# A change to a kernel

A Trainium2 kernel in Tile for eight cores. Each change is traced through the code before it is run; then its result is given, and at the end why.

## The inputs

From the reference program:

~~~python
kernel_name = 'mk_cond_seq_d2_seqx_r2_2882f8'
~~~

The reference program's inputs, by name, type and shape, before any split over the cores:

~~~text
x: bfloat16 [2, 2048, 512]
cond_1024: bfloat16 [2, 512]
L0_cond_w_scale: bfloat16 [512, 512]
L0_cond_w_offset: bfloat16 [512, 512]
L0_cond_wq: bfloat16 [512, 512]
L0_cond_wk: bfloat16 [512, 512]
L0_cond_wv: bfloat16 [512, 512]
L0_cond_wo: bfloat16 [512, 512]
L0_cond_mlp_ln_scale: bfloat16 [512]
L0_cond_w1: bfloat16 [512, 2048]
L0_cond_w2: bfloat16 [2048, 512]
L1_cond_attention_weights: bfloat16 [512, 16]
L1_cond_temperature: bfloat16 [1, 1, 16]
L1_cond_values: bfloat16 [512, 16, 64]
L1_cond_operator: bfloat16 [1024, 512]
L1_cond_ff1: bfloat16 [1024, 512]
L1_cond_ff1_bias: bfloat16 [1, 1, 512]
L1_cond_ff2: bfloat16 [512, 512]
L1_cond_ff2_bias: bfloat16 [1, 1, 512]
L1_cond_ln_gamma: bfloat16 [512]
L1_cond_ln_beta: bfloat16 [512]
~~~

## The kernel

This version passes the check below. Parts that the changes do not touch are left out, as marked.

~~~python
import numpy as np
import concourse.bass as bass
from concourse import mybir
dt = mybir.dt
F32, F16, BF16, I32 = dt.float32, dt.float16, dt.bfloat16, dt.int32
AF = mybir.ActivationFunctionType
ALU = mybir.AluOpType
AX = mybir.AxisListType
PSUM = bass.MemoryType.PSUM
GROUPS = [list(range(8))]
DELTA = 70.0
QSCALE = float(1.0 / np.sqrt(512.0))
GELU_C = float(np.sqrt(2.0 / np.pi))
def input_shard_spec():
    b = ("core_a",)
    h = ("core_b", "hbm")
    return {
        "x": (b, None, None),
        "cond_1024": (b, None),
        "L0_cond_wq": (None, h),
        "L0_cond_wk": (None, h),
        "L0_cond_wv": (None, h),
        "L1_cond_operator": (("core_a", "core_b", "hbm"), None),
    }
def _tables():
    f16 = np.float16
    inv = 10000.0 ** (-np.arange(0, 32, 2, dtype=np.float64) / 32)
    pos = (np.arange(4)[:, None, None] * 128 + np.arange(4)[None, :, None] * 512
           + np.arange(128)[None, None, :]).reshape(-1)
    grid = inv[:, None] * pos[None, :].astype(np.float64)
    cos = np.tile(np.repeat(np.cos(grid), 2, axis=0), (4, 1))
    sin = np.tile(np.repeat(np.sin(grid), 2, axis=0), (4, 1))
    cs = np.stack([cos, sin], axis=1).astype(f16)
    ident = np.eye(128, dtype=f16)
# ... lines 35 to 44 left out
    for h in range(16):
        sel[h, 64 * h:64 * h + 64] = 1.0
    percore = np.zeros((8, 128, 512 + 16), np.float32)
    for r in range(8):
        percore[r, :, :512] = (r % 4) * 512 + 1 + np.arange(512)
        for s in range(8):
            same = s // 4 == r // 4
            percore[r, :, 512 + s] = 1.0 if same and s < r else 0.0
            percore[r, :, 520 + s] = 0.0 if same else -3.0e38
    return cs, c16, sel, percore
class Window:
    def __init__(self, start, end, steps):
        self.start, self.end, self.steps, self.pos = start, end, steps, 0
    def emit(self, hs):
        n = len(self.steps)
        if hs >= self.end:
            due = n
        elif hs < self.start:
            due = 0
        else:
            due = min(n, int(np.ceil(n * (hs + 1 - self.start) / (self.end - self.start))))
        while self.pos < due:
            self.pos += 1
            self.steps[self.pos - 1]()
def kernel(tc, ins, outs):
    nc = tc.nc
    out = outs[0]
    V, S, G, T, SY = nc.vector, nc.scalar, nc.gpsimd, nc.tensor, nc.sync
    cs_t, c16, sel, percore = _tables()
    cs_d, c16_d = nc.inline_tensor(cs_t, "cs_t"), nc.inline_tensor(c16, "c16_t")
    sel_d, pc_d = nc.inline_tensor(sel, "sel_t"), nc.inline_tensor(percore, "pc_t")
    with (
        tc.sbuf_pool(name="w", bufs=1) as wp,
        tc.sbuf_pool(name="act", bufs=1) as ap,
        tc.sbuf_pool(name="tmp", bufs=2) as tp,
        tc.sbuf_pool(name="pt", bufs=3) as ptp,
        tc.tile_pool(name="ps_s", bufs=2, space=PSUM) as pss,
        tc.tile_pool(name="ps_y", bufs=1, space=PSUM) as psy,
        tc.tile_pool(name="ps_m", bufs=2, space=PSUM) as psm,
    ):
        def mps(dtype=F32):
            return psm.tile([128, 512], dtype, tag="m", name="m_ps")
        xr = ins["x"][0].rearrange("(r c p) d -> c p r d", r=4, c=4, p=128)
        xall = ap.tile([128, 4, 4, 512], BF16, name="xall", tag="xt")
        xt = [xall[:, tb] for tb in range(4)]
        for tb in range(4):
            SY.dma_start(out=xt[tb], in_=xr[tb])
        condT = wp.tile([128, 4], BF16, name="condT")
        S.dma_start(out=condT[:], in_=ins["cond_1024"][0].rearrange("(t p) -> p t", p=128))
        wso = wp.tile([128, 8, 512], BF16, name="wso", tag="wso")
        S.dma_start(out=wso[:, 0:4, :], in_=ins["L0_cond_w_scale"].rearrange("(t p) n -> p t n", p=128))
        S.dma_start(out=wso[:, 4:8, :], in_=ins["L0_cond_w_offset"].rearrange("(t p) n -> p t n", p=128))
        wqkv = wp.tile([128, 4, 384], BF16, name="wqkv", tag="wqkv")
        for i, n in enumerate(("k", "q", "v")):
            S.dma_start(out=wqkv[:, :, 128 * i:128 * i + 128],
                        in_=ins["L0_cond_w" + n].rearrange("(t p) n -> p t n", p=128))
        c16s = wp.tile([128, 1024], F16, name="c16s")
        G.dma_start(out=c16s[:], in_=c16_d[:])
        ident, rot, tri = c16s[:, 0:128], c16s[:, 128:256], c16s[:, 256:512]
        ind = c16s[0:4, 512:1024]
        css = wp.tile([128, 2, 2048], F16, name="css", tag="cs")
        for tb in range(4):
            G.dma_start(out=css[:, :, 512 * tb:512 * tb + 512], in_=cs_d[:, :, 512 * tb:512 * tb + 512])
        def loadw(ap_, shape, name, tag=None):
            t = wp.tile(shape, BF16, name=name, **({"tag": tag} if tag else {}))
            SY.dma_start(out=t[:], in_=ap_.rearrange("(t p) n -> p t n", p=128))
            return t
        def small_loads():
            d = {}
            pid = SY.partition_id()
            d["xo"] = ap.tile([128, 4, 512], BF16, name="xo")
            SY.dma_start(out=d["xo"][:], in_=ins["x"][0, bass.ds((pid % 4) * 512, 512), :]
                         .rearrange("(t p) d -> p t d", p=128))
            d["wo"] = loadw(ins["L0_cond_wo"], [128, 4, 512], "wo")
            d["w1"] = loadw(ins["L0_cond_w1"], [128, 4, 2048], "w1", "w1")
            d["w2"] = loadw(ins["L0_cond_w2"], [128, 16, 512], "w2", "w2")
            d["aw"] = loadw(ins["L1_cond_attention_weights"], [128, 4, 16], "aw")
            d["val"] = loadw(ins["L1_cond_values"].rearrange("d h k -> d (h k)"), [128, 4, 1024], "val", "cs")
            d["ff1"] = loadw(ins["L1_cond_ff1"], [128, 8, 512], "ff1", "wso")
            d["ff2"] = loadw(ins["L1_cond_ff2"], [128, 4, 512], "ff2")
            d["pcs"] = wp.tile([128, 528], F32, name="pcs")
            SY.dma_start(out=d["pcs"][:], in_=pc_d[bass.ds(pid, 1)].rearrange("a p f -> (a p) f"))
            d["sels"] = wp.tile([16, 1024], F16, name="sels")
            SY.dma_start(out=d["sels"][:], in_=sel_d[:])
            def colvec(ap1, n, name):
                t = wp.tile([128, n], BF16, name=name)
                SY.dma_start(out=t[:], in_=ap1.rearrange("(t p) -> p t", p=128))
                f = wp.tile([128, n], F32, name=name + "f")
                G.tensor_copy(out=f[:], in_=t[:])
                return f
            d["lnsc"] = colvec(ins["L0_cond_mlp_ln_scale"], 4, "lnsc")
            d["f1b"] = colvec(ins["L1_cond_ff1_bias"][0, 0], 4, "f1b")
            tmpb = wp.tile([16, 1], BF16, name="tmpb")
            SY.dma_start(out=tmpb[:], in_=ins["L1_cond_temperature"][0, 0].rearrange("(p o) -> p o", o=1))
            d["tempf"] = wp.tile([16, 1], F32, name="tempf")
            G.tensor_copy(out=d["tempf"][:], in_=tmpb[:])
            rows = wp.tile([128, 3, 512], BF16, name="rows", tag="wqkv")
            def rowvec(ap1, i):
                SY.dma_start(out=rows[:, i, :], in_=ap1.rearrange("(o n) -> o n", o=1).broadcast_to([128, 512]))
                return rows[:, i, :]
            d["f2b"] = rowvec(ins["L1_cond_ff2_bias"][0, 0], 0)
            d["gam"] = rowvec(ins["L1_cond_ln_gamma"], 1)
            d["bet"] = rowvec(ins["L1_cond_ln_beta"], 2)
            d["opT"] = wp.tile([128, 4, 128], BF16, name="opT")
            SY.dma_start_transpose(out=d["opT"][:], in_=ins["L1_cond_operator"][:, :])
            return d
        ones = wp.tile([128, 32], BF16, name="ones")
        V.memset(ones[:], 1.0)
        eps6 = wp.tile([128, 1], F32, name="eps6")
        V.memset(eps6[:], 1e-6)
        kp = ap.tile([128, 2, 2048], F16, name="kp", tag="kp")
        for hh in range(2):
            G.memset(kp[64 * hh + 32:64 * hh + 33, :, :], 1.0)
        qp = [ap.tile([128, 2, 512], F16, name=f"qp{j}", tag=f"qp{j}") for j in range(4)]
        ysend = [ap.tile([128, 8, 128], F16, name=f"ysend{j}") for j in range(2)] * 2
        yrecv = [ap.tile([128, 8, 128], F16, name=f"yrecv{j}") for j in range(4)]
        k16 = ap.tile([128, 2048], F16, name="k16")
        q16 = ap.tile([128, 2048], F16, name="q16")
        v16 = ap.tile([128, 16, 128], BF16, name="v16")
        def rsqrt_newton(dst, var, n, eps, its=2):
            v = tp.tile([128, n], F32, name="nw_v")
            i = tp.tile([128, n], I32, name="nw_i")
            a = tp.tile([128, n], F32, name="nw_a")
            V.tensor_scalar(v[:], var, eps, None, op0=ALU.add)
            V.tensor_single_scalar(i[:], v[:].bitcast(I32), 1, op=ALU.logical_shift_right)
            V.tensor_scalar(dst.bitcast(I32), i[:], -1, 1597463007, op0=ALU.mult, op1=ALU.add)
            for _ in range(its):
                V.tensor_tensor(out=a[:], in0=dst, in1=dst, op=ALU.mult)
                V.tensor_tensor(out=a[:], in0=a[:], in1=v[:], op=ALU.mult)
                V.tensor_scalar(a[:], a[:], -0.5, 1.5, op0=ALU.mult, op1=ALU.add)
                V.tensor_tensor(out=dst, in0=dst, in1=a[:], op=ALU.mult)
        xn, xnT = {}, {}
        def ln_dve_stats(tb):
            st = tp.tile([128, 4, 6], F32, name="st")
            mv = tp.tile([128, 4, 2], F32, name="mv")
            rstd = tp.tile([128, 4], F32, name="rstd")
            def stat(t):
                V.bn_stats(out=st[:, t, :], in_=xt[tb][:, t, :])
                V.bn_aggr(out=mv[:, t, :], in_=st[:, t, :])
            def fin():
                rsqrt_newton(rstd[:], mv[:, :, 1], 4, 1e-5)
                xn[tb] = tp.tile([128, 4, 512], F16, name="xn", tag="g4")
            def apply(t):
                V.tensor_scalar(xn[tb][:, t, :], xt[tb][:, t, :], mv[:, t, 0:1], rstd[:, t:t + 1],
                                op0=ALU.subtract, op1=ALU.mult)
            return ([lambda t=t: stat(t) for t in range(4)] + [fin]
                    + [lambda t=t: apply(t) for t in range(4)])
        def ln_act_stats(tb):
            sx = tp.tile([128, 4], F32, name="sx")
            sxx = tp.tile([128, 4], F32, name="sxx")
            mean = tp.tile([128, 4], F32, name="mean")
            m2 = tp.tile([128, 4], F32, name="m2")
            var = tp.tile([128, 4], F32, name="var")
            rstd = tp.tile([128, 4], F32, name="rstd")
            nmr = tp.tile([128, 4], F32, name="nmr")
            for t in range(4):
                junk = tp.tile([128, 512], BF16, name="junk", tag="h2")
                S.activation(junk[:], xt[tb][:, t, :], AF.Copy, accum_out=sx[:, t:t + 1])
                S.activation(junk[:], xt[tb][:, t, :], AF.Square, accum_out=sxx[:, t:t + 1])
            V.tensor_scalar(mean[:], sx[:], 1.0 / 512, None, op0=ALU.mult)
            V.tensor_tensor(out=m2[:], in0=mean[:], in1=mean[:], op=ALU.mult)
            V.scalar_tensor_tensor(out=var[:], in0=sxx[:], scalar=1.0 / 512, in1=m2[:], op0=ALU.mult, op1=ALU.subtract)
            rsqrt_newton(rstd[:], var[:], 4, 1e-5)
            V.scalar_tensor_tensor(out=nmr[:], in0=mean[:], scalar=-1.0, in1=rstd[:], op0=ALU.mult, op1=ALU.mult)
            xn[tb] = tp.tile([128, 4, 512], F16, name="xn", tag="g4")
            for t in range(4):
                S.activation(xn[tb][:, t, :], xt[tb][:, t, :], AF.Identity, scale=rstd[:, t:t + 1], bias=nmr[:, t:t + 1])
        def xbar(tb):
            xnT[tb] = tp.tile([128, 4, 512], F16, name="xnT")
            for t in range(4):
                SY.dma_start_transpose(out=xnT[tb][:, :, 128 * t:128 * t + 128], in_=xn[tb][:, t, :])
        for f in ln_dve_stats(0):
            f()
        xnT[0] = tp.tile([128, 4, 512], F16, name="xnT")
        for d in range(4):
            tps = mps(F16)
            for t in range(4):
                T.transpose(tps[:, 128 * t:128 * t + 128], xn[0][:, t, 128 * d:128 * d + 128], ident)
            if d % 2:
                V.tensor_copy(out=xnT[0][:, d, :], in_=tps[:])
            else:
                S.copy(xnT[0][:, d, :], tps[:])
        so_ps = mps()
        for i in range(2):
            for m in range(4):
                for k in range(4):
                    T.matmul(so_ps[:, 4 * i + m:4 * i + m + 1], lhsT=wso[:, 4 * i + k, 128 * m:128 * m + 128],
                             rhs=condT[:, k:k + 1], start=(k == 0), stop=(k == 3))
        so = wp.tile([128, 8], F32, name="so")
        V.tensor_copy(out=so[:], in_=so_ps[:, 0:8])
        off16 = wp.tile([128, 4, 1], F16, name="off16")
        V.tensor_copy(out=off16[:, :, 0], in_=so_ps[:, 4:8])
        w16 = wp.tile([128, 4, 384], F16, name="w16")
# ... lines 238 to 244 left out
        for k in range(4):
            T.matmul(ob_ps[:, 0:128], lhsT=off16[:, k, :].broadcast_to([128, 128]), rhs=wqkv[:, k, 256:384],
                     start=(k == 0), stop=(k == 3))
        ob = wp.tile([128, 2], F32, name="ob")
        V.tensor_copy(out=ob[:, 0:1], in_=ob_ps[:, 128:129])
        V.tensor_scalar(ob[:, 1:2], ob_ps[:, 129:130], QSCALE, None, op0=ALU.mult)
        obv = wp.tile([128, 128], F32, name="obv")
        V.tensor_copy(out=obv[:], in_=ob_ps[:, 0:128])
        def qkv(tb, early=False):
            blk = slice(512 * tb, 512 * tb + 512)
            raw = {}
            st = []
            def proj(i):
                ps = mps()
                for k in range(4):
                    T.matmul(ps[:], lhsT=w16[:, k, 128 * i:128 * i + 128], rhs=xnT[tb][:, k, :],
                             start=(k == 0), stop=(k == 3))
                raw[i] = tp.tile([128, 512], F16, name="raw", tag="u0")
                if early:
                    S.activation(raw[i][:], ps[:], AF.Identity, scale=QSCALE if i else 1.0, bias=ob[:, i:i + 1])
                else:
                    V.tensor_scalar(raw[i][:], ps[:], QSCALE if i else 1.0, ob[:, i:i + 1], op0=ALU.mult, op1=ALU.add)
            def rope(i):
                ps = mps()
                T.matmul(ps[:], lhsT=rot, rhs=raw[i][:], start=True, stop=True)
                t1 = tp.tile([128, 512], F16, name="t1", tag="u1")
                t2 = tp.tile([128, 512], F16, name="t2", tag="u2")
                (V if early else G).tensor_tensor(out=t1[:], in0=raw[i][:], in1=css[:, 0, blk], op=ALU.mult)
                V.tensor_tensor(out=t2[:], in0=ps[:], in1=css[:, 1, blk], op=ALU.mult)
                dst = q16 if i else k16
                V.tensor_tensor(out=dst[:, blk], in0=t1[:], in1=t2[:], op=ALU.add)
            def pad(i, h):
                hh, p = h % 2, h // 2
                if i:
                    G.tensor_copy(out=qp[tb][64 * hh:64 * hh + 32, p, :], in_=q16[32 * h:32 * h + 32, blk])
                else:
                    G.tensor_copy(out=kp[64 * hh:64 * hh + 32, p, blk], in_=k16[32 * h:32 * h + 32, blk])
            vps = {}
            def vproj(t0):
                if t0 == 0:
                    vps[0] = mps()
                for t in (t0, t0 + 1):
                    for k in range(4):
                        T.matmul(vps[0][:, 128 * t:128 * t + 128], lhsT=xnT[tb][:, k, 128 * t:128 * t + 128],
                                 rhs=w16[:, k, 256:384], start=(k == 0), stop=(k == 3))
            def vout():
                V.tensor_tensor(out=v16[:, 4 * tb:4 * tb + 4, :], in0=vps[0][:].rearrange("p (a b) -> p a b", a=4),
                                in1=obv[:].rearrange("p (o b) -> p o b", o=1).broadcast_to([128, 4, 128]), op=ALU.add)
            st = [lambda: proj(0), lambda: proj(1), lambda: rope(0), lambda: rope(1)]
            st += [lambda h=h: pad(0, h) for h in range(4)]
            st += [lambda: vproj(0), lambda: vproj(2), vout]
            st += [lambda h=h: pad(1, h) for h in range(4)]
            return st
        def rowmax(j):
            mx = tp.tile([128, 4, 4], F32, name="mx")
            cn = tp.tile([128, 4, 4], F16, name="cn")
            def one(r, h):
                ps = mps()
                hs = slice(32 * h, 32 * h + 32)
                T.matmul(ps[:], lhsT=q16[hs, 512 * j + 128 * r:512 * j + 128 * r + 128], rhs=k16[hs, 0:512],
                         start=True, stop=True)
                V.reduce_max(mx[:, r, h:h + 1], ps[:], axis=AX.X)
            def fin():
                V.tensor_scalar(cn[:], mx[:], -1.0, -DELTA, op0=ALU.mult, op1=ALU.add)
                ps = mps()
                for r in range(4):
                    T.matmul(ps[0:4, 128 * r:128 * r + 128], lhsT=cn[:, r, :], rhs=ident, start=True, stop=True)
                crow = tp.tile([4, 512], F16, name="crow", tag="h2T")
                V.tensor_copy(out=crow[:], in_=ps[0:4, :])
                for h in range(4):
                    hh, p = h % 2, h // 2
                    SY.dma_start(out=qp[j][64 * hh + 32:64 * hh + 33, p, :], in_=crow[h:h + 1, :])
            return [lambda r=r, h=h: one(r, h) for r in range(4) for h in range(4)] + [fin]
        for f in qkv(0, early=True):
            f()
        ln_act_stats(1)
        xbar(1)
        for f in rowmax(0):
            f()
        pts, ysum = {}, {}
        def scores(j, kt, p):
            if p == 0:
                pts[j, kt] = ptp.tile([128, 4, 512], BF16, name="pt")
            ps = pss.tile([128, 1024], F32, tag="s", name="s_ps")
            for hh in range(2):
                T.matmul(ps[:, 512 * hh:512 * hh + 512], lhsT=kp[64 * hh:64 * hh + 33, p, 128 * kt:128 * kt + 128],
                         rhs=qp[j][64 * hh:64 * hh + 33, p, :], start=True, stop=True)
            S.activation(pts[j, kt][:, 2 * p:2 * p + 2, :].rearrange("p a b -> p (a b)"), ps[:], AF.Exp)
        def pv(j, kt, which):
            if kt == 0 and which == 0:
                ysum[j] = (psy.tile([128, 512], F32, name="y_ps"), psy.tile([128, 512], F32, name="z_ps"))
            acc = ysum[j][which]
            for h in range(4):
                T.matmul(acc[32 * h:32 * h + 32, :], lhsT=(ones[:] if which else v16[:, kt, 32 * h:32 * h + 32]),
                         rhs=pts[j, kt][:, h, :], start=(kt == 0), stop=(kt == 15), tile_position=(0, 32 * h))
        gb = (V.partition_id() // 4) * 4
        st_ = {}
        def send(j):
            y_ps, z_ps = ysum[j]
            rs = tp.tile([128, 512], F32, name="rs", tag="rs")
            V.reciprocal(out=rs[:], in_=z_ps[:])
            V.tensor_tensor(out=ysend[j][:, bass.ds(gb, 4), :], in0=y_ps[:].rearrange("p (a b) -> p a b", a=4),
                            in1=rs[:].rearrange("p (a b) -> p a b", a=4), op=ALU.mult)
            inc = cc.remote_dma_broadcast_einops(yrecv[j][:], ysend[j][:], remote_sem=cc.sems[j],
                                                 rearrange="R p S f -> S p R f")
            cc.wait_inc(cc.sems[j], inc, acquire=[yrecv[j][:]])
        x2 = ap.tile([128, 4, 512], F32, name="x2", tag="x2")
        x2b = ap.tile([128, 4, 512], BF16, name="x2b")
        x2T = ap.tile([128, 4, 512], BF16, name="x2T")
        att = ap.tile([16, 512], F32, name="att")
        def mlp(j, last):
            L = {}
            def s_wo():
                yT = tp.tile([128, 4, 128], F16, name="yT", tag="yT")
                V.tensor_copy(out=yT[:], in_=yrecv[j][:, bass.ds(gb, 4), :])
                ps = mps()
                for g in range(4):
                    T.matmul(ps[:], lhsT=yT[:, g, :], rhs=D["wo"][:, g, :], start=(g == 0), stop=(g == 3))
                L["x1"] = tp.tile([128, 512], F32, name="x1", tag="x1")
                V.tensor_tensor(out=L["x1"][:], in0=ps[:], in1=D["xo"][:, j, :], op=ALU.add)
            def s_ln():
                x1 = L["x1"]
                st2 = tp.tile([128, 6], F32, name="st2")
                mv2 = tp.tile([128, 2], F32, name="mv2")
                V.bn_stats(out=st2[:], in_=x1[:])
                V.bn_aggr(out=mv2[:], in_=st2[:])
                rstd2 = tp.tile([128, 1], F32, name="rstd2")
                rsqrt_newton(rstd2[:], mv2[:, 1:2], 1, 1e-5)
                L["h2"] = tp.tile([128, 512], F16, name="h2", tag="h2")
                V.tensor_scalar(L["h2"][:], x1[:], mv2[:, 0:1], rstd2[:], op0=ALU.subtract, op1=ALU.mult)
            def s_tr():
                tps = mps(F16)
                for d in range(4):
                    T.transpose(tps[:, 128 * d:128 * d + 128], L["h2"][:, 128 * d:128 * d + 128], ident)
                L["h2T"] = tp.tile([128, 4, 128], F16, name="h2T", tag="h2T")
                for d in range(4):
                    V.tensor_scalar(L["h2T"][:, d, :], tps[:, 128 * d:128 * d + 128], D["lnsc"][:, d:d + 1], None,
                                    op0=ALU.mult)
                L["gT"] = tp.tile([128, 16, 128], BF16, name="gT", tag="g4")
            def s_w1(f4, half):
                if half == 0:
                    L["u"] = mps()
                ps = L["u"]
                for f in (2 * half, 2 * half + 1):
                    for d in range(4):
                        T.matmul(ps[:, 128 * f:128 * f + 128],
                                 lhsT=D["w1"][:, d, 128 * (4 * f4 + f):128 * (4 * f4 + f) + 128],
                                 rhs=L["h2T"][:, d, :], start=(d == 0), stop=(d == 3))
                if half == 0:
                    return
                dst = L["gT"][:, 4 * f4:4 * f4 + 4, :].rearrange("p a b -> p (a b)")
                if last:
                    S.activation(dst, ps[:], AF.Gelu_apprx_tanh)
                    return
                ub = tp.tile([128, 512], F16, name="ub", tag="u0")
                sq = tp.tile([128, 512], F16, name="sq", tag="u1")
                th = tp.tile([128, 512], F16, name="th", tag="u2")
                V.tensor_copy(out=ub[:], in_=ps[:])
                V.tensor_tensor(out=sq[:], in0=ub[:], in1=ub[:], op=ALU.mult)
                V.tensor_scalar(sq[:], sq[:], 0.044715, 1.0, op0=ALU.mult, op1=ALU.add)
                V.tensor_tensor(out=sq[:], in0=sq[:], in1=ub[:], op=ALU.mult)
                S.activation(th[:], sq[:], AF.Tanh, scale=GELU_C)
                V.tensor_scalar(th[:], th[:], 1.0, None, op0=ALU.add)
                V.tensor_tensor(out=dst, in0=th[:], in1=ub[:], op=ALU.mult)
            def s_w2(f4):
                if f4 == 0:
                    L["o"] = mps()
                for f in range(4 * f4, 4 * f4 + 4):
                    T.matmul(L["o"][:], lhsT=L["gT"][:, f, :], rhs=D["w2"][:, f, :], start=(f == 0), stop=(f == 15))
            def s_x2():
                V.scalar_tensor_tensor(out=x2[:, j, :], in0=L["o"][:], scalar=1.0 if last else 0.5, in1=L["x1"][:],
                                       op0=ALU.mult, op1=ALU.add)
                (S.copy if last else G.tensor_copy)(x2b[:, j, :], x2[:, j, :])
            def s_x2t():
                tps = mps(BF16)
                for d in range(4):
                    T.transpose(tps[:, 128 * d:128 * d + 128], x2b[:, j, 128 * d:128 * d + 128], identb[:])
                V.tensor_copy(out=x2T[:, :, 128 * j:128 * j + 128], in_=tps[:].rearrange("p (a b) -> p a b", a=4))
            def s_cum():
                ps = mps()
                for d in range(4):
                    o = ps[:, 128 * d:128 * d + 128]
                    for i in range(j + 1):
                        T.matmul(o, lhsT=x2b[:, i, 128 * d:128 * d + 128],
                                 rhs=tri[:, 0:128] if i == j else tri[:, 128:256], start=(i == 0), stop=(i == j))
                L["cx"] = tp.tile([128, 4, 128], BF16, name="cx", tag="yT")
                cxf = L["cx"][:].rearrange("p a b -> p (a b)")
                (S.copy if last else V.tensor_copy)(cxf, ps[:])
            def s_val(m0):
                ps = mps()
                for m in range(4):
                    for d in range(4):
                        T.matmul(ps[:, 128 * m:128 * m + 128],
                                 lhsT=D["val"][:, d, 128 * (m0 + m):128 * (m0 + m) + 128],
                                 rhs=L["cx"][:, d, :], start=(d == 0), stop=(d == 3))
                dst = cum[m0 // 4][:, :, 128 * j:128 * j + 128]
                src = ps[:].rearrange("p (a b) -> p a b", a=4)
                if last and m0:
                    S.copy(dst, src)
                else:
                    V.tensor_copy(out=dst, in_=src)
            def s_att():
                ps = mps()
                for d in range(4):
                    T.matmul(ps[0:16, 0:128], lhsT=D["aw"][:, d, :], rhs=x2T[:, d, 128 * j:128 * j + 128],
                             start=(d == 0), stop=(d == 3))
                V.tensor_copy(out=att[:, 128 * j:128 * j + 128], in_=ps[0:16, 0:128])
            steps = [s_wo, s_ln, s_tr]
            for f4 in range(4):
                steps += [lambda f4=f4: s_w1(f4, 0), lambda f4=f4: s_w1(f4, 1)]
                if last and f4:
                    steps.append(lambda f4=f4: s_w2(f4 - 1))
            steps += [lambda: s_w2(3)] if last else [lambda f4=f4: s_w2(f4) for f4 in range(4)]
            steps += [s_x2, s_cum, s_x2t, lambda: s_val(0), lambda: s_val(4), s_att]
            return steps
        identb = wp.tile([128, 128], BF16, name="identb")
        G.tensor_copy(out=identb[:], in_=ident)
        cumt = ap.tile([128, 8, 512], F32, name="cumt", tag="xt")
        cum = [cumt[:, 0:4], cumt[:, 4:8]]
# ... lines 464 to 466 left out
        stats = ap.tile([128, 8, 16], F32, name="stats")
        wof = ap.tile([128, 8, 512], BF16, name="wof")
        wofm = tp.tile([128, 512], BF16, name="wofm", tag="u0")
        f1c = wp.tile([128, 4], F16, name="f1c")
        f1cT = wp.tile([4, 128], F16, name="f1cT")
        def fuse_w(part):
            ps = mps()
            if part == 0:
                for k in range(4):
                    T.matmul(ps[:], lhsT=D["opT"][:, k, :], rhs=D["ff1"][:, 4 + k, :], start=(k == 0), stop=(k == 3))
                V.tensor_copy(out=wofm[:], in_=ps[:])
            else:
                for m in range(4):
                    for k in range(4):
                        T.matmul(ps[:, m:m + 1], lhsT=D["ff1"][:, 4 + k, 128 * m:128 * m + 128],
                                 rhs=condT[:, k:k + 1], start=(k == 0), stop=(k == 3))
                V.tensor_tensor(out=f1c[:], in0=ps[:, 0:4], in1=D["f1b"][:], op=ALU.add)
                T.matmul(ps[0:4, 128:256], lhsT=f1c[:], rhs=ident, start=True, stop=True)
                V.tensor_copy(out=f1cT[:], in_=ps[0:4, 128:256])
        windows = [
            Window(0, 3, ln_dve_stats(2) + [lambda: xbar(2)]),
            Window(0, 6, qkv(1)),
            Window(4, 11, ln_dve_stats(3) + [lambda: xbar(3)]),
            Window(7, 14, qkv(2)),
            Window(15, 22, qkv(3)),
            Window(16, 28, rowmax(1)),
        ]
        for hs in range(128):
            j, kt, p = hs // 32, (hs % 32) // 2, hs % 2
            if hs == 14:
                D.update(small_loads())
            if hs == 24:
                coll = tc.collective(replica_groups=GROUPS, sems=6,
                                     shared_outs=[y[:] for y in yrecv] + [stats[:], wof[:]])
# ... lines 501 to 503 left out
                cc.wait_inc(cc.sems[5], inc, acquire=[wof[:]])
                fuse_w(1)
            scores(j, kt, p)
            if hs >= 2:
                n = (hs - 2 - p) // 2 if p == 0 else (hs - 3) // 2
                pv(n // 16, n % 16, p)
            if hs >= 32 and hs % 32 == 2:
                send(j - 1)
                windows.append(Window(hs + 8, 32 * (j + 1) + 2, mlp(j - 1, False)))
                if j < 3:
                    windows.append(Window(hs, hs + 12, rowmax(j + 1)))
            for w in windows:
                w.emit(hs)
        for which in range(2):
            pv(3, 15, which)
        send(3)
        for w in windows:
            w.emit(10 ** 6)
        for f in mlp(3, True):
            f()
        stat = ap.tile([128, 16], F32, name="stat")
        V.memset(stat[:], -3.0e38)
        for i in range(2):
            V.tensor_copy(out=stat[:, 4 * i:4 * i + 4], in_=cum[i][:, :, 511])
        V.reduce_max(stat[0:16, 8:9], att[:], axis=AX.X)
        inc = cc.remote_dma_broadcast_einops(stats[:], stat[:], remote_sem=cc.sems[4], repeat="R p f -> S p R f")
        cc.wait_inc(cc.sems[4], inc, acquire=[stats[:]])
        coll.__exit__(None, None, None)
        fps = [pss.tile([128, 1024], F32, tag="s", name="f_ps") for _ in range(2)]
        for t in range(4):
# ... lines 534 to 539 left out
        x2f = ap.tile([128, 4, 512], F32, name="x2f", tag="kp")
        G.tensor_tensor(out=x2f[:], in0=x2[:],
                        in1=D["f2b"].rearrange("p (o f) -> p o f", o=1).broadcast_to([128, 4, 512]), op=ALU.add)
        pcs = D["pcs"]
        pm = ap.tile([128, 8, 8], F32, name="pm")
        V.tensor_tensor(out=pm[:], in0=stats[:, :, 0:8].rearrange("p r d -> p d r"),
                        in1=pcs[:, 512:520].rearrange("p (o r) -> p o r", o=1).broadcast_to([128, 8, 8]), op=ALU.mult)
        pref = ap.tile([128, 8], F32, name="pref")
        V.reduce_sum(pref[:], pm[:], axis=AX.X)
        gm8 = ap.tile([16, 8], F32, name="gm8")
        V.tensor_tensor(out=gm8[:], in0=stats[0:16, :, 8], in1=pcs[0:16, 520:528], op=ALU.add)
        gm = ap.tile([16, 1], F32, name="gm")
        V.reduce_max(gm[:], gm8[:], axis=AX.X)
        nb = ap.tile([16, 1], F32, name="nb")
        V.scalar_tensor_tensor(out=nb[:], in0=gm[:], scalar=-1.0, in1=D["tempf"][:], op0=ALU.mult, op1=ALU.mult)
        e = ap.tile([16, 512], F32, name="e", tag="qp0")
        S.activation(e[:], att[:], AF.Exp, scale=D["tempf"][:], bias=nb[:])
        den = ap.tile([16, 512], F32, name="den", tag="qp1")
        rat = ap.tile([16, 512], BF16, name="rat", tag="qp2")
        def ratio(c):
            V.tensor_tensor(out=den[:, c], in0=e[:, c], in1=pcs[0:16, c], op=ALU.mult)
            V.tensor_scalar(den[:, c], den[:, c], 1e-30, None, op0=ALU.add)
            V.reciprocal(out=den[:, c], in_=den[:, c])
            V.tensor_tensor(out=rat[:, c], in0=e[:, c], in1=den[:, c], op=ALU.mult)
        ov = out.rearrange("b (r t p) d -> p (b r) t d", r=4, t=4, p=128)
        fall2 = [wp.tile([128, 2, 8, 512], BF16, name=f"fall{i}", tag=f"w{i + 1}") for i in range(2)]
        falls = [fall2[t // 2][:, t % 2] for t in range(4)]
        with tc.collective(replica_groups=GROUPS, sems=4, shared_outs=[f[:] for f in fall2]) as c2:
            for t in range(4):
# ... lines 569 to 573 left out
                ao = tp.tile([128, 8, 128], BF16, name="ao", tag="x1")
# ... lines 575 to 583 left out
                rT = tp.tile([128, 4, 128], BF16, name="rT", tag="u0")
# ... lines 585 to 589 left out
                ps = psy.tile([128, 512], F32, name="o_ps", tag=("y_ps" if t % 2 else "z_ps"))
                for k in range(4):
                    T.matmul(ps[:], lhsT=rT[:, k, :], rhs=D["ff2"][:, k, :], start=(k == 0), stop=(k == 3))
                res = tp.tile([128, 512], F32, name="res", tag="rs")
                V.tensor_tensor(out=res[:], in0=ps[:], in1=x2f[:, t, :], op=ALU.add)
                st3 = tp.tile([128, 6], F32, name="st3")
                mv3 = tp.tile([128, 2], F32, name="mv3")
                V.bn_stats(out=st3[:], in_=res[:])
                V.bn_aggr(out=mv3[:], in_=st3[:])
                rstd3 = tp.tile([128, 1], F32, name="rstd3")
                S.activation(rstd3[:], mv3[:, 1:2], AF.Sqrt, bias=eps6[:])
                V.reciprocal(out=rstd3[:], in_=rstd3[:])
                V.scalar_tensor_tensor(out=res[:], in0=res[:], scalar=mv3[:, 0:1], in1=D["gam"],
                                       op0=ALU.subtract, op1=ALU.mult)
                fin = tp.tile([128, 512], BF16, name="fin", tag="u1")
                V.scalar_tensor_tensor(out=fin[:], in0=res[:], scalar=rstd3[:], in1=D["bet"], op0=ALU.mult, op1=ALU.add)
                inc = c2.remote_dma_broadcast_einops(falls[t], fin[:], remote_sem=c2.sems[t], repeat="R p f -> S p R f")
                c2.wait_inc(c2.sems[t], inc, acquire=[falls[t]])
                SY.dma_start(out=ov[:, 0:4, t, :], in_=falls[t][:, 0:4, :])
                S.dma_start(out=ov[:, 4:8, t, :], in_=falls[t][:, 4:8, :])
~~~

## The check

Each version is built for the chip and then run in the instruction-level simulator with its race detector on. The run must end, and the outputs must be finite and agree with the reference within bounds. A version can fail by a data race, a semaphore race, a deadlock, NaN or inf, wrong values, a read of memory that it has not written, or a refusal by the build. The simulator fills memory that was never written with NaN and refuses most reads of bytes that still belong to an earlier tile. Tile gives a tile its slot at its first write; tiles of one tag take their slots in the order in which the code first writes them, while other ready work may be reordered; a deadlock over slots is found when the kernel is built.

## Change 1, to the kernel above

~~~diff
--- before.py
+++ after.py
@@ -8,6 +8,7 @@
 AX = mybir.AxisListType
 PSUM = bass.MemoryType.PSUM
 GROUPS = [list(range(8))]
+ET = mybir.EngineType
 DELTA = 70.0
 QSCALE = float(1.0 / np.sqrt(512.0))
 GELU_C = float(np.sqrt(2.0 / np.pi))
@@ -52,20 +53,18 @@
             percore[r, :, 512 + s] = 1.0 if same and s < r else 0.0
             percore[r, :, 520 + s] = 0.0 if same else -3.0e38
     return cs, c16, sel, percore
-class Window:
-    def __init__(self, start, end, steps):
-        self.start, self.end, self.steps, self.pos = start, end, steps, 0
-    def emit(self, hs):
-        n = len(self.steps)
-        if hs >= self.end:
-            due = n
-        elif hs < self.start:
-            due = 0
-        else:
-            due = min(n, int(np.ceil(n * (hs + 1 - self.start) / (self.end - self.start))))
-        while self.pos < due:
-            self.pos += 1
-            self.steps[self.pos - 1]()
+class Timeline:
+    def __init__(self):
+        self.at = {}
+    def add(self, base, steps):
+        for off, f in steps:
+            self.at.setdefault(base + off, []).append(f)
+    def run(self, hs):
+        for f in self.at.pop(hs, []):
+            f()
+    def rest(self):
+        for hs in sorted(self.at):
+            self.run(hs)
 def kernel(tc, ins, outs):
     nc = tc.nc
     out = outs[0]
@@ -84,27 +83,31 @@
     ):
         def mps(dtype=F32):
             return psm.tile([128, 512], dtype, tag="m", name="m_ps")
+        order = tc.manual_schedule(engines={ET.PE, ET.Activation, ET.DVE, ET.SP})
+        order.__enter__()
         xr = ins["x"][0].rearrange("(r c p) d -> c p r d", r=4, c=4, p=128)
         xall = ap.tile([128, 4, 4, 512], BF16, name="xall", tag="xt")
         xt = [xall[:, tb] for tb in range(4)]
-        for tb in range(4):
-            SY.dma_start(out=xt[tb], in_=xr[tb])
+        SY.dma_start(out=xt[0], in_=xr[0])
+        wqkv = wp.tile([128, 4, 384], BF16, name="wqkv", tag="wqkv")
         condT = wp.tile([128, 4], BF16, name="condT")
+        wso = wp.tile([128, 8, 512], BF16, name="wso", tag="wso")
+        c16s = wp.tile([128, 1024], F16, name="c16s")
+        css = wp.tile([128, 2, 2048], F16, name="css", tag="cs")
         S.dma_start(out=condT[:], in_=ins["cond_1024"][0].rearrange("(t p) -> p t", p=128))
-        wso = wp.tile([128, 8, 512], BF16, name="wso", tag="wso")
-        S.dma_start(out=wso[:, 0:4, :], in_=ins["L0_cond_w_scale"].rearrange("(t p) n -> p t n", p=128))
-        S.dma_start(out=wso[:, 4:8, :], in_=ins["L0_cond_w_offset"].rearrange("(t p) n -> p t n", p=128))
-        wqkv = wp.tile([128, 4, 384], BF16, name="wqkv", tag="wqkv")
+        S.dma_start(out=c16s[:], in_=c16_d[:])
+        SY.dma_start(out=wso[:, 0:4, :], in_=ins["L0_cond_w_scale"].rearrange("(t p) n -> p t n", p=128))
         for i, n in enumerate(("k", "q", "v")):
             S.dma_start(out=wqkv[:, :, 128 * i:128 * i + 128],
                         in_=ins["L0_cond_w" + n].rearrange("(t p) n -> p t n", p=128))
-        c16s = wp.tile([128, 1024], F16, name="c16s")
-        G.dma_start(out=c16s[:], in_=c16_d[:])
+        SY.dma_start(out=wso[:, 4:8, :], in_=ins["L0_cond_w_offset"].rearrange("(t p) n -> p t n", p=128))
+        SY.dma_start(out=css[:, :, 0:512], in_=cs_d[:, :, 0:512])
+        for tb in range(1, 4):
+            SY.dma_start(out=xt[tb], in_=xr[tb])
+        for tb in range(1, 4):
+            SY.dma_start(out=css[:, :, 512 * tb:512 * tb + 512], in_=cs_d[:, :, 512 * tb:512 * tb + 512])
         ident, rot, tri = c16s[:, 0:128], c16s[:, 128:256], c16s[:, 256:512]
         ind = c16s[0:4, 512:1024]
-        css = wp.tile([128, 2, 2048], F16, name="css", tag="cs")
-        for tb in range(4):
-            G.dma_start(out=css[:, :, 512 * tb:512 * tb + 512], in_=cs_d[:, :, 512 * tb:512 * tb + 512])
         def loadw(ap_, shape, name, tag=None):
             t = wp.tile(shape, BF16, name=name, **({"tag": tag} if tag else {}))
             SY.dma_start(out=t[:], in_=ap_.rearrange("(t p) n -> p t n", p=128))
@@ -156,6 +159,9 @@
         for hh in range(2):
             G.memset(kp[64 * hh + 32:64 * hh + 33, :, :], 1.0)
         qp = [ap.tile([128, 2, 512], F16, name=f"qp{j}", tag=f"qp{j}") for j in range(4)]
+        for j in range(4):
+            for hh in range(2):
+                G.memset(qp[j][64 * hh + 32:64 * hh + 33, :, :], 0.0)
         ysend = [ap.tile([128, 8, 128], F16, name=f"ysend{j}") for j in range(2)] * 2
         yrecv = [ap.tile([128, 8, 128], F16, name=f"yrecv{j}") for j in range(4)]
         k16 = ap.tile([128, 2048], F16, name="k16")
@@ -189,7 +195,7 @@
                                 op0=ALU.subtract, op1=ALU.mult)
             return ([lambda t=t: stat(t) for t in range(4)] + [fin]
                     + [lambda t=t: apply(t) for t in range(4)])
-        def ln_act_stats(tb):
+        def ln_act(tb):
             sx = tp.tile([128, 4], F32, name="sx")
             sxx = tp.tile([128, 4], F32, name="sxx")
             mean = tp.tile([128, 4], F32, name="mean")
@@ -197,33 +203,32 @@
             var = tp.tile([128, 4], F32, name="var")
             rstd = tp.tile([128, 4], F32, name="rstd")
             nmr = tp.tile([128, 4], F32, name="nmr")
-            for t in range(4):
+            def stat(t):
                 junk = tp.tile([128, 512], BF16, name="junk", tag="h2")
                 S.activation(junk[:], xt[tb][:, t, :], AF.Copy, accum_out=sx[:, t:t + 1])
                 S.activation(junk[:], xt[tb][:, t, :], AF.Square, accum_out=sxx[:, t:t + 1])
-            V.tensor_scalar(mean[:], sx[:], 1.0 / 512, None, op0=ALU.mult)
-            V.tensor_tensor(out=m2[:], in0=mean[:], in1=mean[:], op=ALU.mult)
-            V.scalar_tensor_tensor(out=var[:], in0=sxx[:], scalar=1.0 / 512, in1=m2[:], op0=ALU.mult, op1=ALU.subtract)
-            rsqrt_newton(rstd[:], var[:], 4, 1e-5)
-            V.scalar_tensor_tensor(out=nmr[:], in0=mean[:], scalar=-1.0, in1=rstd[:], op0=ALU.mult, op1=ALU.mult)
-            xn[tb] = tp.tile([128, 4, 512], F16, name="xn", tag="g4")
-            for t in range(4):
-                S.activation(xn[tb][:, t, :], xt[tb][:, t, :], AF.Identity, scale=rstd[:, t:t + 1], bias=nmr[:, t:t + 1])
+            def fin():
+                V.tensor_scalar(mean[:], sx[:], 1.0 / 512, None, op0=ALU.mult)
+                V.tensor_tensor(out=m2[:], in0=mean[:], in1=mean[:], op=ALU.mult)
+                V.scalar_tensor_tensor(out=var[:], in0=sxx[:], scalar=1.0 / 512, in1=m2[:],
+                                       op0=ALU.mult, op1=ALU.subtract)
+                rsqrt_newton(rstd[:], var[:], 4, 1e-5)
+                V.scalar_tensor_tensor(out=nmr[:], in0=mean[:], scalar=-1.0, in1=rstd[:], op0=ALU.mult, op1=ALU.mult)
+                xn[tb] = tp.tile([128, 4, 512], F16, name="xn", tag="g4")
+            def apply(t):
+                S.activation(xn[tb][:, t, :], xt[tb][:, t, :], AF.Identity, scale=rstd[:, t:t + 1],
+                             bias=nmr[:, t:t + 1])
+            return stat, fin, apply
         def xbar(tb):
             xnT[tb] = tp.tile([128, 4, 512], F16, name="xnT")
             for t in range(4):
                 SY.dma_start_transpose(out=xnT[tb][:, :, 128 * t:128 * t + 128], in_=xn[tb][:, t, :])
-        for f in ln_dve_stats(0):
+        l0 = ln_dve_stats(0)
+        for f in l0:
             f()
-        xnT[0] = tp.tile([128, 4, 512], F16, name="xnT")
-        for d in range(4):
-            tps = mps(F16)
-            for t in range(4):
-                T.transpose(tps[:, 128 * t:128 * t + 128], xn[0][:, t, 128 * d:128 * d + 128], ident)
-            if d % 2:
-                V.tensor_copy(out=xnT[0][:, d, :], in_=tps[:])
-            else:
-                S.copy(xnT[0][:, d, :], tps[:])
+        stat1, fin1, apply1 = ln_act(1)
+        stat1(0)
+        stat1(1)
         so_ps = mps()
         for i in range(2):
             for m in range(4):
@@ -250,6 +255,17 @@
         V.tensor_scalar(ob[:, 1:2], ob_ps[:, 129:130], QSCALE, None, op0=ALU.mult)
         obv = wp.tile([128, 128], F32, name="obv")
         V.tensor_copy(out=obv[:], in_=ob_ps[:, 0:128])
+        xnT[0] = tp.tile([128, 4, 512], F16, name="xnT")
+        for d in range(4):
+            tps = mps(F16)
+            for t in range(4):
+                T.transpose(tps[:, 128 * t:128 * t + 128], xn[0][:, t, 128 * d:128 * d + 128], ident)
+            if d % 2:
+                V.tensor_copy(out=xnT[0][:, d, :], in_=tps[:])
+            else:
+                S.copy(xnT[0][:, d, :], tps[:])
+        stat1(2)
+        stat1(3)
         def qkv(tb, early=False):
             blk = slice(512 * tb, 512 * tb + 512)
             raw = {}
@@ -290,19 +306,19 @@
             def vout():
                 V.tensor_tensor(out=v16[:, 4 * tb:4 * tb + 4, :], in0=vps[0][:].rearrange("p (a b) -> p a b", a=4),
                                 in1=obv[:].rearrange("p (o b) -> p o b", o=1).broadcast_to([128, 4, 128]), op=ALU.add)
-            st = [lambda: proj(0), lambda: proj(1), lambda: rope(0), lambda: rope(1)]
-            st += [lambda h=h: pad(0, h) for h in range(4)]
-            st += [lambda: vproj(0), lambda: vproj(2), vout]
-            st += [lambda h=h: pad(1, h) for h in range(4)]
-            return st
+            def pads(i):
+                for h in range(4):
+                    pad(i, h)
+            return [(0, lambda: proj(0)), (1, lambda: proj(1)), (2, lambda: rope(0)), (3, lambda: rope(1)),
+                    (3, lambda: pads(0)), (4, lambda: vproj(0)), (5, lambda: vproj(2)), (5, vout), (5, lambda: pads(1))]
         def rowmax(j):
             mx = tp.tile([128, 4, 4], F32, name="mx")
             cn = tp.tile([128, 4, 4], F16, name="cn")
             def one(r, h):
                 ps = mps()
-                hs = slice(32 * h, 32 * h + 32)
-                T.matmul(ps[:], lhsT=q16[hs, 512 * j + 128 * r:512 * j + 128 * r + 128], rhs=k16[hs, 0:512],
-                         start=True, stop=True)
+                hh, p = h % 2, h // 2
+                T.matmul(ps[:], lhsT=qp[j][64 * hh:64 * hh + 33, p, 128 * r:128 * r + 128],
+                         rhs=kp[64 * hh:64 * hh + 33, p, 0:512], start=True, stop=True)
                 V.reduce_max(mx[:, r, h:h + 1], ps[:], axis=AX.X)
             def fin():
                 V.tensor_scalar(cn[:], mx[:], -1.0, -DELTA, op0=ALU.mult, op1=ALU.add)
@@ -314,10 +330,12 @@
                 for h in range(4):
                     hh, p = h % 2, h // 2
                     SY.dma_start(out=qp[j][64 * hh + 32:64 * hh + 33, p, :], in_=crow[h:h + 1, :])
-            return [lambda r=r, h=h: one(r, h) for r in range(4) for h in range(4)] + [fin]
-        for f in qkv(0, early=True):
+            return [lambda r=r, h=h: one(r, h) for h in range(4) for r in range(4)] + [fin]
+        for _, f in qkv(0, early=True):
             f()
-        ln_act_stats(1)
+        fin1()
+        for t in range(4):
+            apply1(t)
         xbar(1)
         for f in rowmax(0):
             f()
@@ -396,16 +414,19 @@
                 if last:
                     S.activation(dst, ps[:], AF.Gelu_apprx_tanh)
                     return
-                ub = tp.tile([128, 512], F16, name="ub", tag="u0")
-                sq = tp.tile([128, 512], F16, name="sq", tag="u1")
-                th = tp.tile([128, 512], F16, name="th", tag="u2")
+                L["ub", f4] = ub = tp.tile([128, 512], F16, name="ub", tag=f"u{f4 % 3}")
+                L["sq", f4] = sq = tp.tile([128, 512], F16, name="sq", tag=f"v{f4 % 2}")
                 V.tensor_copy(out=ub[:], in_=ps[:])
                 V.tensor_tensor(out=sq[:], in0=ub[:], in1=ub[:], op=ALU.mult)
                 V.tensor_scalar(sq[:], sq[:], 0.044715, 1.0, op0=ALU.mult, op1=ALU.add)
                 V.tensor_tensor(out=sq[:], in0=sq[:], in1=ub[:], op=ALU.mult)
-                S.activation(th[:], sq[:], AF.Tanh, scale=GELU_C)
+            def s_tanh(f4):
+                S.activation(L["sq", f4][:], L["sq", f4][:], AF.Tanh, scale=GELU_C)
+            def s_gelu(f4):
+                th = L["sq", f4]
                 V.tensor_scalar(th[:], th[:], 1.0, None, op0=ALU.add)
-                V.tensor_tensor(out=dst, in0=th[:], in1=ub[:], op=ALU.mult)
+                V.tensor_tensor(out=L["gT"][:, 4 * f4:4 * f4 + 4, :].rearrange("p a b -> p (a b)"), in0=th[:],
+                                in1=L["ub", f4][:], op=ALU.mult)
             def s_w2(f4):
                 if f4 == 0:
                     L["o"] = mps()
@@ -449,14 +470,19 @@
                     T.matmul(ps[0:16, 0:128], lhsT=D["aw"][:, d, :], rhs=x2T[:, d, 128 * j:128 * j + 128],
                              start=(d == 0), stop=(d == 3))
                 V.tensor_copy(out=att[:, 128 * j:128 * j + 128], in_=ps[0:16, 0:128])
-            steps = [s_wo, s_ln, s_tr]
+            def s_w1f(f4):
+                s_w1(f4, 0)
+                s_w1(f4, 1)
+            tail = [s_x2, s_cum, s_x2t, lambda: s_val(0), lambda: s_val(4), s_att]
+            if last:
+                steps = [s_wo, s_ln, s_tr] + [lambda f4=f4: s_w1f(f4) for f4 in range(4)]
+                steps += [lambda f4=f4: s_w2(f4) for f4 in range(4)] + tail
+                return list(enumerate(steps))
+            steps = [(0, s_wo), (1, s_ln), (5, s_tr)]
             for f4 in range(4):
-                steps += [lambda f4=f4: s_w1(f4, 0), lambda f4=f4: s_w1(f4, 1)]
-                if last and f4:
-                    steps.append(lambda f4=f4: s_w2(f4 - 1))
-            steps += [lambda: s_w2(3)] if last else [lambda f4=f4: s_w2(f4) for f4 in range(4)]
-            steps += [s_x2, s_cum, s_x2t, lambda: s_val(0), lambda: s_val(4), s_att]
-            return steps
+                steps += [(7 + f4, lambda f4=f4: s_w1f(f4)), (10 + f4, lambda f4=f4: s_tanh(f4)),
+                          (11 + f4, lambda f4=f4: s_gelu(f4)), (13 + f4, lambda f4=f4: s_w2(f4))]
+            return steps + list(zip((17, 19, 20, 21, 22, 23), tail))
         identb = wp.tile([128, 128], BF16, name="identb")
         G.tensor_copy(out=identb[:], in_=ident)
         cumt = ap.tile([128, 8, 512], F32, name="cumt", tag="xt")
@@ -483,17 +509,17 @@
                 V.tensor_tensor(out=f1c[:], in0=ps[:, 0:4], in1=D["f1b"][:], op=ALU.add)
                 T.matmul(ps[0:4, 128:256], lhsT=f1c[:], rhs=ident, start=True, stop=True)
                 V.tensor_copy(out=f1cT[:], in_=ps[0:4, 128:256])
-        windows = [
-            Window(0, 3, ln_dve_stats(2) + [lambda: xbar(2)]),
-            Window(0, 6, qkv(1)),
-            Window(4, 11, ln_dve_stats(3) + [lambda: xbar(3)]),
-            Window(7, 14, qkv(2)),
-            Window(15, 22, qkv(3)),
-            Window(16, 28, rowmax(1)),
-        ]
+        line = Timeline()
+        line.add(0, qkv(1))
+        l2, l3 = ln_dve_stats(2), ln_dve_stats(3)
+        line.add(0, [(i // 2, f) for i, f in enumerate(l2)] + [(4, lambda: xbar(2))])
+        line.add(5, [(i // 2, f) for i, f in enumerate(l3)] + [(4, lambda: xbar(3))])
+        line.add(8, qkv(2))
+        line.add(15, qkv(3))
+        line.add(16, [(i, f) for i, f in enumerate(rowmax(1))])
         for hs in range(128):
             j, kt, p = hs // 32, (hs % 32) // 2, hs % 2
-            if hs == 14:
+            if hs == 12:
                 D.update(small_loads())
             if hs == 24:
                 coll = tc.collective(replica_groups=GROUPS, sems=6,
@@ -504,22 +530,21 @@
                 cc.wait_inc(cc.sems[5], inc, acquire=[wof[:]])
                 fuse_w(1)
             scores(j, kt, p)
-            if hs >= 2:
-                n = (hs - 2 - p) // 2 if p == 0 else (hs - 3) // 2
-                pv(n // 16, n % 16, p)
+            if hs >= 2 and p == 0:
+                n = hs // 2 - 1
+                pv(n // 16, n % 16, 0)
+                pv(n // 16, n % 16, 1)
             if hs >= 32 and hs % 32 == 2:
                 send(j - 1)
-                windows.append(Window(hs + 8, 32 * (j + 1) + 2, mlp(j - 1, False)))
+                line.add(hs + 8, mlp(j - 1, False))
                 if j < 3:
-                    windows.append(Window(hs, hs + 12, rowmax(j + 1)))
-            for w in windows:
-                w.emit(hs)
+                    line.add(hs, [(i // 2, f) for i, f in enumerate(rowmax(j + 1))])
+            line.run(hs)
         for which in range(2):
             pv(3, 15, which)
         send(3)
-        for w in windows:
-            w.emit(10 ** 6)
-        for f in mlp(3, True):
+        line.rest()
+        for _, f in mlp(3, True):
             f()
         stat = ap.tile([128, 16], F32, name="stat")
         V.memset(stat[:], -3.0e38)
@@ -607,3 +632,4 @@
                 c2.wait_inc(c2.sems[t], inc, acquire=[falls[t]])
                 SY.dma_start(out=ov[:, 0:4, t, :], in_=falls[t][:, 0:4, :])
                 S.dma_start(out=ov[:, 4:8, t, :], in_=falls[t][:, 4:8, :])
+        order.__exit__(None, None, None)
~~~

### Trace

1. The diff in order.
   - `ET` names engines; `Window` becomes `Timeline`, a dictionary from half-step to steps.
   - `tc.manual_schedule` covers PE, Activation, DVE and SP.
   - Loads of `c16s`, `wso` and `css` move from `G`/`S` to `S`/`SY`.
   - `qp[j]` rows 32 and 96 get `G.memset` to 0.0.
   - `ln_act_stats` becomes `ln_act`, split into `stat`/`fin`/`apply`; the transposes of `xn[0]` move later.
   - `qkv` steps get offsets; `rowmax` reads `qp`/`kp` over 33 rows instead of `q16`/`k16`.
   - `s_w1` uses tags `u0`,`u1`,`u2` for `ub` and new tags `v0`,`v1` for `sq`; tanh and gelu become steps.
   - `mlp`, the window list, `small_loads` (hs 12) and `pv` are retimed; `order.__exit__` ends the kernel.

2. Moved loads. `c16s`, `css` and `wso` keep their shapes and source slices. Four pieces of 512 columns still cover `css`, so every byte is written under the same names. `S` and `SY` may issue plain DMAs.

3. Can the fixed order deadlock on `g4` or `xnT`, two slots each? `xn[2]` is first written at hs 2 into the slot of `xn[0]`, read only by earlier transposes. `xnT[2]` comes at hs 4 after `qkv(0)`. `xn[3]` comes at hs 7 after `xbar(1)`. `xnT[3]` comes at hs 9, and `xnT[1]` was last read at hs 5 by `vproj(2)`. Each release precedes its claim.

4. PSUM tag `m`, two slots. `vps[0]` is held from hs 4 to 5 of `qkv(1)`, leaving one slot for other steps. `L["o"]` is held from offset 13 to 17; for `mlp(0)` at base 42 that is hs 55 to 59. `s_w1f(3)` is at 52, and `rowmax(2)` ends at 34 + 8 = 42. One slot always stays free, and the consumers of each use are emitted inside its own step. This closes.

5. `ub`/`sq` lifetimes. `sq` for f4 = 0 is written at base+7 and last read at base+11; f4 = 2 shares `v0` and takes its second slot at base+9. `ub` for f4 = 0 and 3 share `u0`, whose slots suffice. Data order is sound: tanh at 10+f4, gelu at 11+f4, `s_w2` at 13+f4, with `s_w2(0)` reading only blocks written by `s_gelu(0)` at 11.

6. `rowmax` over 33 rows. `kp` row 32 is 1.0 and the `qp` row is 0.0 from the new memset, so the extra product is zero. Row 32 is overwritten only in `fin`, whose matmul inputs derive from every `one`. The partition starts of both operands match, 0 or 64. This closes for the row maximum.

7. Does every `fin` come before the scores that use its row? `rowmax(1)` has 17 steps at `16 + i`; `fin` has i = 16 and lands at hs 32. In the loop, `scores(j, kt, p)` precedes `line.run(hs)`. At hs 32, j = 1, kt = 0, p = 0, so `scores(1, 0, 0)` is emitted before `fin` has written the row. It reads the memset 0.0, and `exp` lacks the shift −max − 70 that later key tiles get. Heads 0 and 1 of block 1 then weight keys 0..127 far too heavily. The old `Window(16, 28, rowmax(1))` ended earlier. For j = 2, `fin` is at 34 + 8 = 42, before 64; for j = 3, 74 before 96. So one score tile is wrong.

8. Space, since two new tags enter a crowded pool. In `tp`, `sq` is 512 × 2 = 1024 bytes; two tags times two buffers add 4096. Tags `u0`, `u1`, `u2` all survive, through `raw`, `t1`, `t2`, `fin` and `ub`, so nothing is given back. The pools are added with tiny tiles at 32 bytes.
   - `w`: `wso` 8192, `wqkv` 3072, `c16s` 2048, `cs` 8192, `wo` 4096, `w1` 16384, `w2` 16384, `aw` 128, `ff2` 4096, `pcs` 2112, `sels` 2048, `opT` 1024, `w16` 3072, `obv` 512, `identb` 256, `f1cT` 256, small ones 448: 72320.
   - `act`: `xt` 16384, `xo` 4096, `kp` 8192, four `qp` 8192, two `ysend` 4096, four `yrecv` 8192, `k16`, `q16`, `v16` 12288, `x2` 8192, `x2b` and `x2T` 8192, `att` 2048, `stats` 512, `wof` 8192, `stat` 64, `pm` 256, four small 128: 89024.
   - `pt`: 3 × 4096 = 12288.
   - `tmp`, one buffer: `g4` 4096, `xnT` 4096, `u0` to `u2` 3072, `h2` 1024, `h2T` 1024, `rs` 2048, `x1` 2048, `yT` 1024, statistics 736: 19168; twice is 38336.
   
   Before: 72320 + 89024 + 12288 + 38336 = 211968.

9. The limit. The Trainium skill's SBUF page gives 224 KiB active less 16 KiB of descriptor scratch, about 208 KiB, or 212992 bytes per partition. The passing version stands 1024 bytes below it, which agrees with its having been built. After the change: 211968 + 4096 = 216064, which is 3072 over.

10. Could the sum be too high? Dropping all rounding of the tiny tiles saves well under 2 KiB. Shared tags (`cs`, `wso`, `wqkv`, `xt`, `kp`, `qp0` to `qp2`, `w1`, `w2`) were counted once. Unprinted lines can only add tiles. All pools are open in one `with`, so none reuses another's bytes. The overrun stands, if the 208 KiB figure, given as approximate, is what the allocator uses.

11. Remaining places. `pv` at hs 2 uses n = 0 for both sums, and hs 126 uses n = 62; the trailing loop does kt = 15 of j = 3, so no tile is missed. `line.rest()` finds `mlp(2)` at base 106, ending at hs 129, and runs those steps. `small_loads` at hs 12 reuses `css` and `wqkv`, while `qkv(3)` reads `css` until hs 18. `val` on `SY` takes slot `cs` only after that, so SP stalls until later DVE work finishes; the `SY` DMAs that rope needs are already issued (`xbar(3)` at hs 9). `rowmax(1)`'s row DMA is queued later and not needed by `qkv(3)`. No cycle shows.

12. Two faults. The score tile at hs 32 is wrong on every schedule, if a run is reached. The allocation of `v0` and `v1` comes before any run and exceeds the stated SBUF by 3 KiB, so the build should refuse first. If the allocator has more room than stated, the fault of step 7 is the one met.

Verdict before the run: the build refuses it (chance of passing: 5 in 100).

### Result

The version was refused by the build.

~~~text
ValueError: Not enough space for pool "pt" with 12 kb per partition, max_allocated=0 in MemoryType.SB. There was 8.84375 kb per partition left
Pool allocated at kernel.py:94
~~~

## Trying a fix

Steps 8 and 9 found the overrun: with the `v0` and `v1` tags, "pt" asks 12 KiB where 8.84375 remain, 3232 bytes short. `sq` must leave both tags; `g4` has an idle buffer then. Step 7's late `fin` at hs 32 needs mending too.

~~~diff
--- before.py
+++ after.py
@@ -416,5 +416,7 @@
                     return
                 L["ub", f4] = ub = tp.tile([128, 512], F16, name="ub", tag=f"u{f4 % 3}")
-                L["sq", f4] = sq = tp.tile([128, 512], F16, name="sq", tag=f"v{f4 % 2}")
+                if f4 == 0:
+                    L["sqs"] = tp.tile([128, 4, 512], F16, name="sqs", tag="g4")
+                L["sq", f4] = sq = L["sqs"][:, f4, :]
                 V.tensor_copy(out=ub[:], in_=ps[:])
                 V.tensor_tensor(out=sq[:], in0=ub[:], in1=ub[:], op=ALU.mult)
@@ -517,5 +519,5 @@
         line.add(8, qkv(2))
         line.add(15, qkv(3))
-        line.add(16, [(i, f) for i, f in enumerate(rowmax(1))])
+        line.add(15, [(i, f) for i, f in enumerate(rowmax(1))])
         for hs in range(128):
             j, kt, p = hs // 32, (hs % 32) // 2, hs % 2
~~~

Dropping four buffers of 1024 bytes frees 4096, so "pt" fits with 864 to spare. The tile `sqs` takes 4096 bytes of `g4`, written at base+7 and last read at base+14; `gT` takes the other buffer from base+11, and both are free before the next block. `rowmax(1)` now ends at hs 31, before `scores(1, 0, 0)`. What remains uncertain is the fixed engine order, which no build has yet tested, around the stalled `val` load and the left-out lines. Chance of passing: 70 in 100.

The patched version passed the check.

The run confirms that `pt` fits and nothing else fails; the patched version was not run on a chip. The patch cures the overrun and keeps the split of the GELU into `s_w1f`, `s_tanh` and `s_gelu`. It gives up an idle `g4` buffer during `mlp`; tag `xnT`, idle by then, would also serve. "`sq` must leave both tags" is too strong: other space could be freed. The move of `rowmax(1)` to base 15 was not run alone; the printed order calls for it, but no run shows the fault without it.

## Why change 1 failed

Without `offset=`, only tiles of one tag share slots: that rule, from the Tile model, decides the case. A new tag costs its largest tile times the tag's `bufs` (here the pool's), whether or not other tags lie idle. Before the change `sq` lived in `u1`, which `t1` had already paid for. For the score row, a read emitted before the row's write gets the memset value; the old window, ending at half-step 28, protected it.

On a chip. The build refuses this version, so no program exists and nothing reaches a chip.

The trace in hindsight. The verdict was right, by the true cause. Step 9 is off in two figures: "stands 1024 bytes below it" should be 864, and "which is 3072 over" should be 3232. The listed tiles in step 8 recount to 211968, so the 160-byte gap lies in left-out lines or in the approximate limit; neither is shown. The doubt in step 10 is settled only as far as the verdict needs: whatever room the allocator has, it was too little. Step 7 recounts correctly from the printed code.

To carry over. When a change gives a temporary a new pool tag without `offset=`, multiply its largest tile's bytes by the tag's `bufs` (here the pool's) and add every open SBUF pool, checking whether any old tag really disappears.
